# A change to a kernel

A Trainium2 kernel in Tile for eight cores. Each change is traced through the code before it is run; then its result is given, and at the end why.

## The reference

~~~python
import numpy as np
import jax
import jax.numpy as jnp
def _softmax(x, axis=-1):
    return jax.nn.softmax(x, axis=axis)
def _gelu(x):
    return jax.nn.gelu(x, approximate=True)
def _silu(x):
    return jax.nn.silu(x)
def _sigmoid(x):
    return jax.nn.sigmoid(x)
def _layernorm(x, axis=-1, eps=1e-05):
    m = jnp.mean(x, axis=axis, keepdims=True)
    v = jnp.var(x, axis=axis, keepdims=True)
    return (x - m) / jnp.sqrt(v + eps)
def _scatter_add(tgt, idx, src, axis=0):
    return tgt.at[idx].add(src)
def _segment_sum(src, seg, n):
    return jax.ops.segment_sum(src, seg, n)
kernel_name = 'mk_adj_resnorm_d1_adj_r2_c4870f'
def setup_float32(seed: int=0):
    np.random.seed(seed)
    _w = jnp.asarray
    def _rec_inputs():
        import jax
        import jax.numpy as jnp
        _gk = jax.random.key(0)
        x = -0.001547 + 1.001 * jax.random.normal(jax.random.fold_in(_gk, 1), (1354, 64), jnp.float32)
        _w = (1.0 + jnp.arange(1354, dtype=jnp.float32)) ** (-0.5)
        _w = _w / _w.mean()
        _pij = jnp.clip(0.0118168 * _w[:, None] * _w[None, :], 0.0, 1.0)
        _a = jax.random.uniform(jax.random.fold_in(_gk, 2), (1354, 1354)) < _pij
        _a = jnp.logical_or(_a, jnp.eye(1354, dtype=bool))
        _af = _a.astype(jnp.float32)
        _af = _af * jax.random.uniform(jax.random.fold_in(_gk, 3), (1354, 1354), jnp.float32, 0.05, 1)
        adj = _af
        return (x, adj)
    x, adj = _rec_inputs()
    def _L0_gnn_setup():
        import jax, jax.numpy as jnp
        import numpy as np
        def _laplacian(A):
            d = jnp.sum(A, axis=-1)
            dinv = 1.0 / jnp.sqrt(d)
            return A * dinv[:, None] * dinv[None, :]
        def _poly(A, theta):
            t = jax.nn.sigmoid(theta)
            N = A.shape[-1]
            P = jnp.eye(N, dtype=A.dtype)
            seg = P
            for i in range(theta.shape[0]):
                seg = seg @ A
                P = P + seg * t[i]
            return P
        key = jax.random.key(0)
        k1, k2, k3, k4 = jax.random.split(key, 4)
        N, DIN, DOUT, K_CHEB = (2048, 64, 64, 2)
        return {'x': jax.random.normal(k1, (N, DIN), dtype=jnp.float32), 'A': jax.random.uniform(k2, (N, N), dtype=jnp.float32), 'theta': jax.random.normal(k3, (K_CHEB,), dtype=jnp.float32), 'W': jax.random.normal(k4, (DOUT, DIN), dtype=jnp.float32) / np.float32(np.sqrt(DIN)), 'b': jnp.zeros((DOUT,), dtype=jnp.float32), 'k': 4}
    _L0_gnn_all = _L0_gnn_setup()
    _L0_gnn_in = {k: v for k, v in _L0_gnn_all.items() if k in ('theta', 'W', 'b')}
    del _L0_gnn_all
    return {'x': x, 'adj': adj, 'L0_gnn_theta': _L0_gnn_in['theta'], 'L0_gnn_W': _L0_gnn_in['W'], 'L0_gnn_b': _L0_gnn_in['b']}
def reference_float32(x, adj, L0_gnn_theta, L0_gnn_W, L0_gnn_b):
    import jax
    import jax.numpy as jnp
    def _L0_gnn_ref(x, A, theta, W, b, k):
        import jax, jax.numpy as jnp
        import numpy as np
        def _laplacian(A):
            d = jnp.sum(A, axis=-1)
            dinv = 1.0 / jnp.sqrt(d)
            return A * dinv[:, None] * dinv[None, :]
        def _poly(A, theta):
            t = jax.nn.sigmoid(theta)
            N = A.shape[-1]
            P = jnp.eye(N, dtype=A.dtype)
            seg = P
            for i in range(theta.shape[0]):
                seg = seg @ A
                P = P + seg * t[i]
            return P
        S = _laplacian(A)
        S = _poly(S, theta)
        S = _laplacian(S)
        rank = jnp.argsort(jnp.argsort(-S, axis=-1), axis=-1)
        mask = jnp.where(rank < k, jnp.float32(1.0), jnp.float32(0.0))
        S = S * mask
        x = S @ x
        return x @ W.T + b
    x = _layernorm(x + _L0_gnn_ref(x, adj, L0_gnn_theta, L0_gnn_W, L0_gnn_b, 4), axis=-1)
    return x
_drawn_inputs = setup_float32
def setup_float32(seed=0):
    import zlib
    import numpy as np
    out = dict(_drawn_inputs(seed))
    spreads = {'L0_gnn_b': (0.0, 0.1)}
    factors = {'L0_gnn_theta': 64.0}
    for name, (base, spread) in spreads.items():
        noise = np.random.default_rng([zlib.crc32(name.encode()), seed]).standard_normal(out[name].shape)
        drawn = base * np.exp(spread * noise) if base else spread * noise
        out[name] = jnp.asarray(drawn.astype(out[name].dtype))
    for name, factor in factors.items():
        out[name] = (out[name] * factor).astype(out[name].dtype)
    return out
def setup_inputs():
    return {k: jnp.asarray(v).astype(jnp.bfloat16) for k, v in setup_float32(0).items()}
def reference(**inputs):
    out = reference_float32(**{k: v.astype(jnp.float32) for k, v in inputs.items()})
    return jax.tree.map(lambda v: v.astype(jnp.bfloat16), out)
~~~

## The kernel

This version passes the check below.

~~~python
import numpy as np
import concourse.bass as bass
from concourse import mybir
BF = mybir.dt.bfloat16
F32 = mybir.dt.float32
ALU = mybir.AluOpType
ACTF = mybir.ActivationFunctionType
ET = mybir.EngineType
N = 1354
R = 170
NT = 11
NB = 11
HB = (80, 90)
HO = (0, 80)
def region(b, h):
    c, o = (b // 2, b % 2) if b < 6 else ((3, 0), (4, 0), (3, 1), (5, 0), (4, 1))[b - 6]
    return c, o * R + HO[h]
def col(t):
    return 10 if t == 10 else 2 * t if t < 5 else 2 * (t - 5) + 1
CH = [(0, 256), (256, 512), (512, 768), (768, 1024), (1024, 1280), (1280, N)]
def input_shard_spec():
    return {}
def kernel(tc, ins, outs):
    nc = tc.nc
    x, A, theta, W, bias, out = (
        ins["x"], ins["adj"], ins["L0_gnn_theta"], ins["L0_gnn_W"], ins["L0_gnn_b"], outs[0],
    )
    G8 = [list(range(8))]
    sync = mybir.DependencyInfo(mybir.DependencyClass.Sync, mybir.DependencyReason.DATA)
    tab = np.zeros((8, 128, 26), np.float32)
    for r in range(8):
        for m in range(16):
            tab[r, 16 * r + m, m] = 1.0
        for m in range(min(10, 74 - 10 * r)):
            tab[r, 10 * r + m, 16 + m] = 1.0
    tabd = nc.inline_tensor(tab.reshape(1024, 26), name="rank_rows")
    oned = nc.inline_tensor(np.ones((48, 1), np.float32), name="ones")
    pid = nc.sync.partition_id()
    apid = nc.scalar.partition_id()
    with tc.sbuf_pool(name="sb", bufs=1) as sb, tc.psum_pool(name="ps", bufs=2) as pp, tc.psum_pool(name="pT", bufs=1) as pT:
        def ps(shape, dt=F32):
            return pp.tile(shape, dt, tag="ps", name="ps")
        def st(shape, dt, name):
            return sb.tile(shape, dt, name=name)
        Aa = st([128, NT, N], BF, "Aa")
        own = st([96, 2, 128 * NT], BF, "own")
        ATf = st([128, NT * R + 48], BF, "ATf")
        Lf = st([128, NT * R + 48], BF, "Lf")
        AT = ATf[:, 0:NT * R].rearrange("p (t r) -> p t r", r=R)
        L = Lf[:, 0:NT * R].rearrange("p (t r) -> p t r", r=R)
        E = st([128, 26], F32, "E")
        Ed = st([128, 11, 16], F32, "Ed")
        junk = st([96, 2, N], BF, "junk")
        ident = st([128, 128], BF, "ident")
        idf = st([128, 128], F32, "idf")
        zz = st([128, 2 * R], BF, "zz")
        xj = st([128, 10, 64], BF, "xj")
        xl = st([74, 64], BF, "xl")
        xT = st([64, NB, 128], BF, "xT")
        cen = st([64, 64], BF, "cen")
        xW = st([128, NB, 64], BF, "xW")
        Wt = st([64, 64], BF, "Wt")
        WT = st([64, 64], BF, "WT")
        xo = st([96, 2, 64], BF, "xo")
        bb = st([96, 64], BF, "bb")
        xb = st([96, 2, 64], F32, "xb")
        xbm = st([96, 2], F32, "xbm")
        th = st([128, 2], BF, "th")
        tt = st([128, 2], F32, "tt")
        eps = st([96, 1], F32, "eps")
        warm = st([96, 1], F32, "warm")
        sg = [st([128, 2 * R], BF, f"sg{i}") for i in range(3)]
        Gh = [st([128, 2 * R + 48], BF, f"Gh{i}") for i in range(3)]
        xWh = st([128, 6, 64], BF, "xWh")
        xbc = st([96, 2, 64], F32, "xbc")
        sco = st([96, 2], F32, "sco")
        epb = st([96, 2], F32, "epb")
        W6 = (2 * R, 2 * R, 2 * R, 2 * R, 2 * R, R)
        Gt = [st([128, W6[i] + 80], F32, f"G{i}") for i in range(6)]
        St = [st([128, W6[i] + 48], BF, f"S{i}") for i in range(6)]
        dk = st([128, 11], F32, "dk")
        sel = st([66, 11], BF, "sel")
        lk = st([128, 11], F32, "lk")
        rd = st([128, 11], F32, "rd")
        u0 = st([128, 11, 1], BF, "u0")
        yk = st([128, 11], F32, "yk")
        u1 = st([128, 11, 2], BF, "u1")
        yo = st([96, 2], F32, "yo")
        wo = st([96, 2], F32, "wo")
        res = st([96, 2, 64], BF, "res")
        every = st([80, 16, 64], BF, "every")
        every10 = st([40, 2, 64], BF, "every10")
        dp = st([96, 2, 2], F32, "dp")
        dsum = st([96, 2], F32, "dsum")
        sdo = st([96, 2], F32, "sdo")
        sto = st([96, 2], F32, "sto")
        yt = st([96, 2], F32, "yt")
        co = st([96, 2], F32, "co")
        cj = st([128, 11], F32, "cj")
        e = st([128, 11], F32, "e")
        ic3 = st([128, 6, 11], BF, "ic3")
        icS = st([66, 128], BF, "icS")
        icT = st([66, 11, 128], BF, "icT")
        t8 = st([96, 2, 8], F32, "t8")
        top = st([96, 2, 15, 8], F32, "top")
        TT = st([128, 2, 3, 8, 32], F32, "TT")
        cand = st([128, 2, 3, 3, 8], F32, "cand")
        with tc.collective(replica_groups=G8, shared_outs=[dk[:], yk[:], cj[:], every[:], every10[:]], sems=5) as cc, \
                tc.manual_schedule(engines={ET.PE, ET.Activation, ET.DVE, ET.SP, ET.Pool}):
            s_d, s_y, s_w, s_o, s_p = cc.sems
            nc.vector.memset(eps[:], 1e-5)
            nc.scalar.dma_start(out=th[:], in_=theta[:].partition_broadcast(128))
            nc.scalar.activation(warm[:], eps[:], ACTF.Sigmoid)
            def own_rows(dst, src, eng, pid, eng1, r1):
                v = src[0:1280, :].rearrange("(b m) j -> b m j", m=128)
                ra = nc.s_assert_within(pid * 10 + 1280, 0, 1350)
                rb = nc.s_assert_within(pid * 10 + 1284 - ((pid + 1) >> 3) * 70, 0, 1348,
                                        skip_runtime_bounds_check_because="10 * rank + 1284, 70 less on rank 7")
                eng.dma_start(out=dst[0:80, 0], in_=v[0:5, bass.ds(pid * 16, 16), :])
                eng1.dma_start(out=dst[0:80, 1], in_=v[5:10, bass.ds(r1 * 16, 16), :])
                eng.dma_start(out=dst[80:84, 1], in_=src[bass.ds(ra, 4), :])
                eng.dma_start(out=dst[84:90, 1], in_=src[bass.ds(rb, 6), :])
            def load_rows(i, t0=0, t1=10, after=None):
                c0, c1 = CH[i]
                d = nc.sync.dma_start(out=Aa[:, t0:t1, c0:c1],
                                      in_=A[128 * t0:128 * t1, c0:c1].rearrange("(t p) j -> p t j", p=128))
                if after is not None:
                    tc.add_manual_dep(d.ins, after.ins.name, sync,
                                      reason="exchanges go ahead of the rows in the DMA queue")
            def load_last(i, after=None):
                c0, c1 = CH[i]
                d = nc.sync.dma_start(out=Aa[0:74, 10, c0:c1], in_=A[1280:N, c0:c1])
                if after is not None:
                    tc.add_manual_dep(d.ins, after.ins.name, sync,
                                      reason="exchanges go ahead of the rows in the DMA queue")
            own_rows(own[:, :, 0:N], A, nc.sync, pid, nc.scalar, apid)
            nc.sync.dma_start(out=xj[:], in_=x[0:1280, :].rearrange("(p b) f -> p b f", b=10))
            load_rows(0, 0, 7)
            nc.sync.dma_start(out=E[:], in_=tabd[bass.ds(pid * 128, 128), :])
            nc.gpsimd.memset(ident[:], 0.0)
            nc.gpsimd.affine_select(out=ident[:], in_=ident[:], compare_op=ALU.not_equal, fill=1.0, base=0,
                                    pattern=[[-1, 128]], channel_multiplier=1)
            nc.gpsimd.memset(yk[64:128, 10:11], 0.0)
            nc.gpsimd.memset(cj[64:128, 10:11], 1.0)
            nc.gpsimd.dma_start(out=dk[80:128, 10:11], in_=oned[:, :])
            nc.gpsimd.dma_start(out=xl[:], in_=x[1280:N, :])
            nc.gpsimd.dma_start(out=Wt[:], in_=W[:, :])
            nc.gpsimd.memset(cen[:], -1.0 / 64)
            nc.gpsimd.affine_select(out=cen[:], in_=cen[:], compare_op=ALU.not_equal, fill=1.0 - 1.0 / 64, base=0,
                                    pattern=[[-1, 64]], channel_multiplier=1)
            nc.vector.memset(zz[:], 0.0)
            nc.vector.memset(own[:, :, N:], 0.0)
            for i in range(4):
                nc.vector.memset(Gt[i][:, W6[i]:], 0.0)
            nc.vector.memset(Gt[3][:, R:R + 8], 0.0)
            nc.vector.memset(Gt[4][:], 0.0)
            nc.vector.memset(Gt[5][:], 0.0)
            for i in range(6):
                nc.vector.memset(St[i][:, W6[i]:], 0.0)
            for i in range(3):
                nc.vector.memset(Gh[i][:, 2 * R:], 0.0)
            nc.vector.memset(xo[:], 0.0)
            nc.vector.memset(dp[:], 0.5)
            nc.vector.memset(ATf[:, NT * R:], 0.0)
            nc.vector.memset(Lf[:, NT * R:], 0.0)
            nc.vector.memset(top[:], 0.0)
            nc.vector.memset(t8[:], 0.0)
            nc.vector.tensor_copy(idf[:], ident[:])
            nc.scalar.activation(tt[:], th[:], ACTF.Sigmoid)
            nc.scalar.activation(warm[:], eps[:], ACTF.Abs_reciprocal_sqrt)
            Tf = [pT.tile([128, 512], F32, tag=f"T{i}", name="T") for i in range(6)]
            Tb = [v[:, 0:2 * R] for v in Tf]
            def pair(v):
                return v.rearrange("p (o r) -> p o r", r=R)
            def t_zero(c):
                nc.tensor.matmul(Tb[c][:], zz[:, 0:128], zz[:], start=True, stop=False, skip_group_check=True)
            for c in (0, 1, 2, 3, 4, 5, 0, 1, 2, 3, 4):
                t_zero(c)
            gpid = nc.gpsimd.partition_id()
            def own_sum(h, k):
                m = HB[h]
                i = nc.vector.tensor_scalar(junk[0:m, h, 0:k], own[0:m, h, 0:k], 1.0, 0.0, ALU.mult, ALU.add,
                                            accum_out=dp[0:m, h, 0:1])
                nc.scalar.activation(junk[0:m, h, k:N], own[0:m, h, k:N], ACTF.Copy, accum_out=dp[0:m, h, 1:2])
                return i
            def own_t(h, pa, ts):
                m = HB[h]
                return [nc.tensor.transpose(pa[:, k, 0:m], own[0:m, h, 128 * t:128 * t + 128], ident[0:m, 0:m])
                        for k, t in enumerate(ts)]
            v0, v2, v3 = (Tb[c][:].bitcast(BF) for c in (0, 2, 3))
            pa0 = v3[:, 0:640].rearrange("p (t m) -> p t m", m=80)
            pa3 = v0[:, 0:240].rearrange("p (t m) -> p t m", m=80)
            pa2 = v0[:, 240:330].unsqueeze(1)
            px1 = v2[0:64, 0:256].rearrange("p (b n) -> p b n", n=128)
            pxl = v2[0:64, 256:330]
            own_sum(0, 900)
            own_t(0, pa0, range(8))
            own_t(0, pa3, range(8, 11))
            di = own_sum(1, 900)
            nc.vector.tensor_tensor(dsum[:], dp[:, :, 0], dp[:, :, 1], ALU.add)
            def share_rows(dst, src, sem):
                inc = cc.remote_dma_broadcast_einops(dst[:, 0:10], src[0:80, :], remote_sem=sem,
                                                     repeat="R (b s) f -> S (R s) (b f)", sizes={"s": 16, "b": 5})
                return inc + cc.remote_dma_broadcast_einops(dst[0:80, 10:11], src[80:90, 1:2], remote_sem=sem,
                                                            repeat="R s f -> S (R s) f", sizes={"s": 10})
            inc = share_rows(dk, dsum, s_d)
            cc.wait_inc(s_d, inc, acquire=[dk[:]])
            pa1 = ps([128, 10, 90], BF)
            oi = own_t(1, pa1, range(10))
            own_t(1, pa2, [10])
            nc.vector.tensor_copy(AT[:, 8:, 0:80], pa3)
            nc.vector.tensor_copy(AT[:, 10, 80:R], pa2[:, 0, :])
            nc.vector.tensor_copy(AT[:, 0:8, 0:80], pa0)
            nc.scalar.copy(AT[:, 5:10, 80:R], pa1[:, 5:10])
            nc.vector.tensor_copy(AT[:, 0:5, 80:R], pa1[:, 0:5])
            load_rows(0, 7, 10, oi[4])
            load_last(0)
            load_rows(1, 0, 5)
            xTv = xT[:, 0:10, :].rearrange("d b p -> d (b p)").rearrange("d (p b) -> d b p", b=10)
            px0 = ps([64, 8, 128], BF)
            for b in range(8, 10):
                nc.tensor.transpose(px1[:, b - 8, :], xj[:, b, :], ident[:])
            nc.tensor.transpose(pxl, xl[:], ident[0:74, 0:74])
            nc.scalar.copy(xTv[:, 8:10], px1)
            nc.scalar.copy(xT[:, 10, 0:74], pxl)
            for b in range(8):
                nc.tensor.transpose(px0[:, b, :], xj[:, b, :], ident[:])
            t_zero(3)
            t_zero(2)
            def t_init(c):
                o, i = ((pair(Tb[c][:]), AT[:, 2 * c:2 * c + 2, :]) if c < 3 else
                        (pair(Tb[c][:]), AT[:, 6:9:2, :] if c == 3 else AT[:, 7:11:3, :]) if c < 5 else
                        (Tb[5][:, 0:R], AT[:, 9, :]))
                nc.scalar.activation(o, i, ACTF.Copy, scale=tt[:, 0:1])
            def t_diag(*bs):
                c, o = region(bs[0], 0)
                o += 16 * bs[0]
                k = col(bs[0])
                if len(bs) == 1:
                    w = 16 if bs[0] < 10 else 10
                    v, d = Tb[c][:, o:o + w], Ed[:, k, 0:w]
                else:
                    w = region(bs[1], 0)[1] + 16 * bs[1] - o
                    v = Tf[c][:, o:o + 2 * w].rearrange("p (o w) -> p o w", w=w)[:, :, 0:16]
                    d = Ed[:, k:col(bs[1]) + 1:col(bs[1]) - k, :]
                nc.vector.tensor_tensor(v, v, d, ALU.add)
            nc.scalar.activation(u0[:, :, 0], dk[:], ACTF.Abs_reciprocal_sqrt)
            nc.scalar.activation(sdo[:], dsum[:], ACTF.Abs_reciprocal_sqrt)
            nc.vector.reciprocal(rd[:], dk[:])
            nc.scalar.activation(lk[:], rd[:], ACTF.Copy, scale=tt[:, 1:2])
            def scale_rows(eng, t):
                k = slice(col(t), col(t) + 1)
                if eng is nc.scalar:
                    nc.scalar.activation(L[:, t, :], AT[:, t, :], ACTF.Copy, scale=lk[:, k])
                elif eng is nc.gpsimd:
                    eng.tensor_scalar(L[:, t, :], AT[:, t, :], lk[:, k], None, ALU.mult)
                elif t < 2:
                    return eng.tensor_scalar(L[:, t, :], AT[:, t, :], rd[:, k], tt[:, 1:2], ALU.mult, ALU.mult)
                else:
                    return eng.tensor_scalar(L[:, t, :], AT[:, t, :], lk[:, k], None, ALU.mult)
            li = [scale_rows(nc.vector, t) for t in (0, 1, 2, 3, 4, 6, 10)]
            scale_rows(nc.gpsimd, 9)
            scale_rows(nc.scalar, 5)
            def matvec(pv, m, v):
                for h in range(2):
                    for t in range(NT):
                        o = t * R + HO[h]
                        nc.tensor.matmul(pv[:, h], m[:, o:o + 128], v[:, col(t)],
                                         start=False, stop=(t == NT - 1), skip_group_check=True)
            py = Tb[5][:, R:R + 2].unsqueeze(2)
            matvec(py, ATf, u0)
            nc.scalar.copy(yo[:].unsqueeze(2), py[0:96])
            scale_rows(nc.scalar, 8)
            scale_rows(nc.scalar, 7)
            inc = share_rows(yk, yo, s_y)
            cc.wait_inc(s_y, inc, acquire=[yk[:]])
            nc.gpsimd.tensor_tensor(Ed[:, 0:10], E[:, 0:16].unsqueeze(1).to_broadcast([128, 10, 16]),
                                    dk[:, 0:10].unsqueeze(2).to_broadcast([128, 10, 16]), ALU.mult)
            nc.gpsimd.tensor_tensor(Ed[:, 10, 0:10], E[:, 16:26], dk[:, 10:11].to_broadcast([128, 10]), ALU.mult)
            nc.gpsimd.memset(sel[:], 0.0)
            for z in range(6):
                nc.gpsimd.affine_select(out=sel[:], in_=sel[:], compare_op=ALU.not_equal, fill=1.0, base=-11 * z,
                                        pattern=[[-1, 11]], channel_multiplier=1)
            nc.vector.tensor_copy(u1[:, :, 0], yk[:])
            nc.vector.tensor_tensor(u1[:, :, 1], yk[:], u1[:, :, 0], ALU.subtract)
            nc.vector.tensor_tensor(sdo[:], sdo[:], dsum[:], ALU.mult)
            nc.vector.tensor_scalar(sto[:], sdo[:], tt[0:96, 0:1], None, ALU.mult)
            for h in range(2):
                nc.vector.scalar_tensor_tensor(yt[:, h:h + 1], yo[:, h:h + 1], sto[:, h:h + 1], dsum[:, h:h + 1], ALU.mult, ALU.add)
            load_rows(1, 5, 10, li[0])
            load_last(1)
            load_rows(2, 0, 5)
            load_rows(2, 5, 10)
            load_last(2)
            def block(b, ts=range(NT), h=None):
                n = 128 if b < 10 else 74
                c, o = region(b, h or 0)
                i0, i1 = (0, R) if h is None else (HO[h], HO[h] + HB[h])
                for t in ts:
                    k = 128 if t < 10 else 74
                    nc.tensor.matmul(Tb[c][0:n, o:o + i1 - i0], Aa[0:k, t, 128 * b:128 * b + n], L[0:k, t, i0:i1],
                                     start=(b == 0 and t == 0), stop=(t == NT - 1), skip_group_check=True)
            block(0, (0,))
            pw = ps([64, 64])
            nc.tensor.matmul(pw[:], Wt[:], cen[:], start=True, stop=True, skip_group_check=True)
            nc.scalar.copy(WT[:], pw[:])
            block(0, (1, 5, 2, 3, 9, 4, 8, 6, 10, 7))
            t_init(1)
            nc.scalar.copy(xTv[:, 0:8], px0[:])
            t_init(2)
            block(1, range(4))
            pz = Tb[5][:, R + 8:R + 12].rearrange("p (h z) -> p h z", z=2)
            matvec(pz, Lf, u1)
            block(1, range(4, NT))
            t_diag(2, 3)
            nc.vector.tensor_reduce(wo[:], pz[0:96], mybir.AxisListType.X, ALU.add)
            for h in range(2):
                wi = nc.vector.scalar_tensor_tensor(wo[:, h:h + 1], wo[:, h:h + 1], sdo[:, h:h + 1], yt[:, h:h + 1],
                                               ALU.mult, ALU.add)
            ci = nc.scalar.activation(co[:], wo[:], ACTF.Abs_reciprocal_sqrt)
            inc = share_rows(cj, co, s_w)
            nc.gpsimd.dma_start(out=bb[:], in_=bias[:].partition_broadcast(96))
            own_rows(xo, x, nc.gpsimd, gpid, nc.gpsimd, gpid)
            cc.wait_inc(s_w, inc, acquire=[cj[:]])
            load_rows(3, 0, 5, wi)
            load_rows(3, 5, 10)
            load_last(3)
            load_rows(4, 0, 5)
            load_rows(4, 5, 10)
            load_last(4)
            load_rows(5)
            load_last(5)
            t_init(3)
            t_init(4)
            t_diag(4)
            t_diag(5)
            nc.vector.scalar_tensor_tensor(pair(Tb[0][:]), AT[:, 0:2, :], tt[:, 0:1], pair(Tb[0][:]), ALU.mult, ALU.add)
            t_diag(0, 1)
            block(2)
            block(3)
            nc.vector.reciprocal(e[:], cj[:])
            nc.vector.tensor_scalar(e[:], e[:], -0.5, None, ALU.mult)
            for z in (0, 4):
                nc.vector.tensor_copy(ic3[:, z:z + 2], e[:].unsqueeze(1).to_broadcast([128, 2, 11]))
            nc.vector.tensor_tensor(ic3[:, 2:4], e[:].unsqueeze(1).to_broadcast([128, 2, 11]), ic3[:, 0:2], ALU.subtract)
            t_init(5)
            t_diag(6, 8)
            t_diag(7)
            t_diag(10)
            def xw(g):
                bs = range(0, 6) if g == 0 else range(6, NB)
                px = ps([128, 6, 64], F32)
                for b in bs:
                    n = 128 if b < 10 else 74
                    nc.tensor.matmul(px[0:n, b - bs[0], :], xT[:, b, 0:n], WT[:], start=True, stop=True,
                                     skip_group_check=True)
                return px
            def xw_copy(g, px):
                if g == 0:
                    nc.scalar.activation(xWh[:], px[:], ACTF.Copy, scale=0.5)
                else:
                    nc.scalar.copy(xW[:, 6:10, :], px[:, 0:4])
                    nc.scalar.copy(xW[0:74, 10, :], px[0:74, 4])
            def icvec():
                pi = ps([66, 128], BF)
                nc.tensor.transpose(pi[:], ic3[:].rearrange("p z c -> p (z c)"), ident[:])
                nc.scalar.copy(icS[:], pi[:])
            def evac(b, h=None):
                c, o = region(b, h or 0)
                n = 128 if b < 10 else 74
                w = R if h is None else HB[h]
                nc.scalar.activation(Gt[c][0:n, o:o + w], Tb[c][0:n, o:o + w], ACTF.Copy, scale=cj[0:n, col(b):col(b) + 1])
            F, Z = 1, 0
            def to_rows(dst, b, h):
                c, o = region(b, h)
                n = 128 if b < 10 else 74
                nc.tensor.matmul(dst, Gt[c][0:n, o:o + HB[h]], idf[0:n, 0:n], start=True, stop=True, is_transpose=True,
                                 skip_group_check=True)
            def squares(c):
                for h in range(2):
                    nc.vector.transpose(TT[:, h, :, 2 * c:2 * c + 2, :].rearrange("p c k b -> p k c b"),
                                        pair(Gt[c][:, HO[h]:HO[h] + 2 * R])[:, :, 0:96].rearrange("p k (c b) -> p k c b", b=32))
            def square(b, hs=(1, 0)):
                for h in hs:
                    c, o = region(b, h)
                    nc.vector.transpose(TT[:, h, :, b, :], Gt[c][:, o:o + 96].rearrange("p (c b) -> p c b", b=32))
            def square_max(p, hs=(1, 0), ks=range(3)):
                k0, k1 = ((0, 4), (4, 6), (6, 8))[p]
                for k in ks:
                    for h in hs:
                        nc.vector.max(cand[:, h, k, p, :], TT[:, h, k, k0:k1, :].rearrange("p k b -> p (k b)"))
            def gather_max():
                P, V, C = nc.gpsimd.tensor_copy, nc.vector.tensor_copy, nc.scalar.copy
                for k, cps in enumerate(((P, P, P, P), (C, C, P, P), (V, V, V, C))):
                    for q in range(4):
                        cps[q](top[32 * k:32 * k + 32, :, 3 * q:3 * q + 3, :], cand[32 * q:32 * q + 32, :, k])
            def centre_own(part):
                p = nc.gpsimd
                if part == 0:
                    p.tensor_tensor(sco[:], wo[:], co[:], ALU.mult)
                    p.tensor_scalar(epb[:], wo[:], 1e-5, None, ALU.mult)
                elif part == 1:
                    p.tensor_tensor(xb[:], xo[:], bb[:].unsqueeze(1).to_broadcast([96, 2, 64]), ALU.add)
                else:
                    p.tensor_scalar(xbm[:], xbm[:], -1.0 / 64, None, ALU.mult)
                    for h in (F, Z):
                        p.tensor_scalar(xbc[:, h], xb[:, h], xbm[:, h:h + 1], sco[:, h:h + 1], ALU.add, ALU.mult)
            def keep_warm(k):
                for c in range(k):
                    nc.tensor.matmul(Tb[c % 4][:], zz[:, 0:128], zz[:], start=False, stop=False, skip_group_check=True)
            def icmask(k0, k1):
                nc.gpsimd.tensor_tensor(icT[:, k0:k1], icS[:].unsqueeze(1).to_broadcast([66, k1 - k0, 128]),
                                        sel[:, k0:k1].unsqueeze(2).to_broadcast([66, k1 - k0, 128]), ALU.mult)
            pr = [None, None]
            def aggregate(b, src, xs, h, last, first=False):
                n = 128 if b < 10 else 74
                c, o = region(b, h)
                m = 128 if h == 0 or src is Gh else HB[h]
                nc.tensor.matmul(pr[h][0:m, :], src[c][0:n, o:o + m], xs[0:n, b, :],
                                 start=first, stop=last, skip_group_check=True)
            def early(h):
                m = HB[h]
                for b in range(6):
                    aggregate(b, Gh, xWh, h, False, b == 0 and h == F)
            def spare_rows(b, h, c):
                n = 128 if b < 10 else 74
                g, o = region(b, h)
                v = Tf[c][0:HB[h], 2 * R:2 * R + n]
                nc.tensor.matmul(v, Gt[g][0:n, o:o + HB[h]], idf[0:n, 0:n], start=False, stop=True, is_transpose=True,
                                 skip_group_check=True)
                return v
            def top_of(b, h, v):
                nc.vector.max(top[0:HB[h], h, b + 4, :], v)
            def top_final(h):
                k = 14 if h == F else 15
                nc.vector.max(t8[0:HB[h], h, :], top[0:HB[h], h, 0:k].rearrange("p c e -> p (c e)"))
            th3 = st([96, 2, 6, 11], BF, "th3")
            thT = st([66, R], BF, "thT")
            pt = [None, None]
            sq = st([96, 2, 64], F32, "sq")
            vs = st([96, 2], F32, "vs")
            rs = st([96, 2], F32, "rs")
            def threshold(h):
                m = HB[h]
                hi = t8[0:m, h, :].bitcast(BF)[:, 7:10:2]
                nc.vector.tensor_copy(th3[0:m, h, 0:4, :].rearrange("p (z v) c -> p z v c", v=2),
                                      hi.unsqueeze(1).unsqueeze(3).to_broadcast([m, 2, 2, 11]))
                nc.vector.tensor_tensor(th3[0:m, h, 4:6, :], t8[0:m, h, 3:5].unsqueeze(2).to_broadcast([m, 2, 11]),
                                        hi.unsqueeze(2).to_broadcast([m, 2, 11]), ALU.subtract)
            def threshold_row(h):
                pt[h] = Tf[2][0:66, 2 * R:2 * R + HB[h]] if h == F else Tf[2][0:66, 2 * R + 90:2 * R + 170]
                nc.tensor.matmul(pt[h], th3[0:HB[h], h, :, :].rearrange("p z c -> p (z c)"), ident[0:HB[h], 0:HB[h]],
                                 start=False, stop=True, skip_group_check=True)
            def threshold_copy(h):
                nc.scalar.copy(thT[:, HO[h]:HO[h] + HB[h]], pt[h][:, 0:HB[h]])
            def compare(h, bs):
                for b in bs:
                    c, o = region(b, h)
                    n = 128 if b < 10 else 74
                    nc.tensor.matmul(Tb[c][0:n, o:o + HB[h]], icT[:, col(b), 0:n], thT[:, HO[h]:HO[h] + HB[h]],
                                     start=False, stop=True, skip_group_check=True)
            def half(v, c, h):
                if c < 5:
                    return pair(v[c][:, 0:2 * R])[:, :, HO[h]:HO[h] + HB[h]]
                return v[c][:, HO[h]:HO[h] + HB[h]]
            def direct(c, h):
                nc.vector.scalar_tensor_tensor(half(St, c, h), half(Tb, c, h), 0.0, half(Gt, c, h), ALU.is_ge, ALU.mult)
            def sign(c, h):
                nc.scalar.activation(half(sg, c, h), half(Tb, c, h), ACTF.Sign)
            def signed(eng, c, h):
                eng.tensor_tensor(half(St, c, h), half(sg, c, h), half(Gh, c, h), ALU.mult)
            def own_part(h):
                m = HB[h]
                nc.tensor.matmul(pr[h], idf[0:m, :], xbc[0:m, h, :], start=False, stop=False, skip_group_check=True)
            def late(h, bs, last=True):
                for b in bs:
                    aggregate(b, St, xWh if b < 6 else xW, h, last and b == bs[-1])
            def normalise(h):
                m = HB[h]
                nc.scalar.activation(sq[0:m, h, :], pr[h][0:m], ACTF.Square, accum_out=vs[0:m, h:h + 1])
                nc.scalar.activation(rs[0:m, h:h + 1], vs[0:m, h:h + 1], ACTF.Abs_reciprocal_sqrt, bias=epb[0:m, h:h + 1],
                                     scale=1.0 / 64)
                if h == F:
                    nc.vector.tensor_scalar(res[0:m, h, :], pr[h][0:m], rs[0:m, h:h + 1], None, ALU.mult)
                else:
                    nc.scalar.activation(res[0:m, h, :], pr[h][0:m], ACTF.Copy, scale=rs[0:m, h:h + 1])
            for b in range(4):
                evac(b)
            block(4)
            squares(0)
            squares(1)
            square_max(0)
            t_diag(9)
            nc.scalar.copy(Gh[0][:, 0:2 * R], Gt[0][:, 0:2 * R])
            nc.scalar.copy(Gh[1][:, 0:2 * R], Gt[1][:, 0:2 * R])
            block(5)
            evac(4)
            evac(5)
            icvec()
            centre_own(0)
            icmask(0, 9)
            squares(2)
            square_max(1)
            block(6)
            evac(6)
            nc.scalar.copy(Gh[2][:, 0:2 * R], Gt[2][:, 0:2 * R])
            square(6)
            block(7)
            evac(7)
            square(7)
            square_max(2)
            block(8, range(0, 5), h=F)
            block(8, range(0, 5), h=Z)
            px0 = xw(0)
            block(8, range(5, NT), h=F)
            evac(8, F)
            block(9, h=F)
            evac(9, F)
            block(8, range(5, NT), h=Z)
            evac(8, Z)
            top_of(8, F, spare_rows(8, F, 1))
            centre_own(1)
            gather_max()
            nc.vector.tensor_reduce(xbm[:], xb[:], mybir.AxisListType.X, ALU.add)
            centre_own(2)
            icmask(9, 11)
            block(10, h=F)
            evac(10, F)
            block(9, h=Z)
            evac(9, Z)
            xw_copy(0, px0)
            pn = ps([96, 202])
            to_rows(pn[0:HB[F], 0:128], 9, F)
            to_rows(pn[0:HB[F], 128:202], 10, F)
            top_of(9, F, pn[0:HB[F], :])
            z8 = spare_rows(8, Z, 0)
            block(10, h=Z)
            evac(10, Z)
            top_of(8, Z, z8)
            top_final(F)
            threshold(F)
            z9 = spare_rows(9, Z, 5)
            top_of(9, Z, z9)
            pr[F] = ps([128, 64])
            early(F)
            own_part(F)
            z10 = spare_rows(10, Z, 4)
            threshold_row(F)
            threshold_copy(F)
            top_of(10, Z, z10)
            px1 = xw(1)
            xw_copy(1, px1)
            top_final(Z)
            threshold(Z)
            pr[Z] = Tf[5][:, R + 20:R + 84]
            early(Z)
            compare(F, (6, 8, 0, 1, 7, 10, 2, 3, 4, 5))
            threshold_row(Z)
            compare(F, (9,))
            own_part(Z)
            sign(0, F)
            signed(nc.gpsimd, 0, F)
            sign(1, F)
            threshold_copy(Z)
            sign(2, F)
            signed(nc.gpsimd, 2, F)
            direct(3, F)
            direct(4, F)
            direct(5, F)
            signed(nc.vector, 1, F)
            compare(Z, (6, 8, 0, 1, 7, 10, 9, 2, 3, 4, 5))
            sign(0, Z)
            signed(nc.gpsimd, 0, Z)
            direct(3, Z)
            sign(1, Z)
            sign(2, Z)
            direct(5, Z)
            direct(4, Z)
            signed(nc.vector, 1, Z)
            signed(nc.vector, 2, Z)
            late(F, (6, 8, 7, 10, 9, 2, 3, 0, 1), False)
            late(Z, (6, 8, 9), False)
            late(F, (4, 5))
            normalise(F)
            late(Z, (7, 10, 2, 3, 0, 1, 4, 5))
            normalise(Z)
            incs = [None, None]
            for h in (F, Z):
                incs[h] = cc.remote_dma_broadcast_einops(every[40 * h:40 * h + 40], res[0:80, h, :], remote_sem=(s_o, s_p)[h],
                                                         repeat="R (b s) f -> S (b R) s f", sizes={"s": 16, "b": 5})
                if h == 1:
                    incs[h] += cc.remote_dma_broadcast_einops(every10[:], res[80:90, h, :], remote_sem=s_p,
                                                              repeat="R (s r) f -> S (R s) r f", sizes={"s": 5})
            ov = out[0:1280, :].rearrange("(p r) f -> p (r f)", r=16)
            ev = every[:].rearrange("p s f -> p (s f)")
            ev10 = every10[:].rearrange("p s f -> p (s f)")
            cc.wait_inc(s_p, incs[1], acquire=[every[40:80], every10[:]])
            nc.sync.dma_start(out=ov[40:80], in_=ev[40:80])
            nc.gpsimd.dma_start(out=out[1280:N, :].rearrange("(p r) f -> p (r f)", r=2), in_=ev10[0:37])
            cc.wait_inc(s_o, incs[0], acquire=[every[0:40]])
            nc.sync.dma_start(out=ov[0:40], in_=ev[0:40])
~~~

## The check

Each version is built for the chip and then run in the instruction-level simulator with its race detector on. The run must end, and the outputs must be finite and agree with the reference within bounds. A version can fail by a data race, a semaphore race, a deadlock, NaN or inf, wrong values, a read of memory that it has not written, or a refusal by the build. The simulator fills memory that was never written with NaN and refuses most reads of bytes that still belong to an earlier tile. Tile gives a tile its slot at its first write; tiles of one tag take their slots in the order in which the code first writes them, while other ready work may be reordered; a deadlock over slots is found when the kernel is built. The race detector takes semaphore waits and drains, with what follows from them, as order. Queue order serves between TensorE's matmuls and transposes, except in the row-tile case below; on another engine it does not order a compute instruction's write after an earlier compute instruction's read, whatever the distance. It also counts as data races, when nothing orders them, two engines on one PSUM bank and 32-partition quadrant, reads included; two matmuls from different row tiles of one tiling mode into one bank and quadrant; and two Pool instructions in which different Q7 cores both read or both write the same 16 partitions, the cores being counted from each operand's start partition. A wait on an engine's compute instruction covers its earlier compute instructions. Most reads of SBUF or PSUM bytes last written under another tensor's name are refused, padding included.

## Change 1, to the kernel above

~~~diff
--- before.py
+++ after.py
@@ -54,9 +54,8 @@
         ident = st([128, 128], BF, "ident")
         idf = st([128, 128], F32, "idf")
         zz = st([128, 2 * R], BF, "zz")
-        xj = st([128, 10, 64], BF, "xj")
-        xl = st([74, 64], BF, "xl")
-        xT = st([64, NB, 128], BF, "xT")
+        xoT = st([64, 2, 90], BF, "xoT")
+        xwo = st([96, 2, 64], BF, "xwo")
         cen = st([64, 64], BF, "cen")
         xW = st([128, NB, 64], BF, "xW")
         Wt = st([64, 64], BF, "Wt")
@@ -71,7 +70,6 @@
         warm = st([96, 1], F32, "warm")
         sg = [st([128, 2 * R], BF, f"sg{i}") for i in range(3)]
         Gh = [st([128, 2 * R + 48], BF, f"Gh{i}") for i in range(3)]
-        xWh = st([128, 6, 64], BF, "xWh")
         xbc = st([96, 2, 64], F32, "xbc")
         sco = st([96, 2], F32, "sco")
         epb = st([96, 2], F32, "epb")
@@ -105,19 +103,16 @@
         top = st([96, 2, 15, 8], F32, "top")
         TT = st([128, 2, 3, 8, 32], F32, "TT")
         cand = st([128, 2, 3, 3, 8], F32, "cand")
-        with tc.collective(replica_groups=G8, shared_outs=[dk[:], yk[:], cj[:], every[:], every10[:]], sems=5) as cc, \
+        with tc.collective(replica_groups=G8, shared_outs=[dk[:], yk[:], cj[:], xW[:], every[:], every10[:]], sems=6) as cc, \
                 tc.manual_schedule(engines={ET.PE, ET.Activation, ET.DVE, ET.SP, ET.Pool}):
-            s_d, s_y, s_w, s_o, s_p = cc.sems
+            s_d, s_y, s_w, s_o, s_p, s_x = cc.sems
             nc.vector.memset(eps[:], 1e-5)
             nc.scalar.dma_start(out=th[:], in_=theta[:].partition_broadcast(128))
             nc.scalar.activation(warm[:], eps[:], ACTF.Sigmoid)
-            def own_rows(dst, src, eng, pid, eng1, r1):
-                v = src[0:1280, :].rearrange("(b m) j -> b m j", m=128)
+            def last_rows(dst, src, eng, pid):
                 ra = nc.s_assert_within(pid * 10 + 1280, 0, 1350)
                 rb = nc.s_assert_within(pid * 10 + 1284 - ((pid + 1) >> 3) * 70, 0, 1348,
                                         skip_runtime_bounds_check_because="10 * rank + 1284, 70 less on rank 7")
-                eng.dma_start(out=dst[0:80, 0], in_=v[0:5, bass.ds(pid * 16, 16), :])
-                eng1.dma_start(out=dst[0:80, 1], in_=v[5:10, bass.ds(r1 * 16, 16), :])
                 eng.dma_start(out=dst[80:84, 1], in_=src[bass.ds(ra, 4), :])
                 eng.dma_start(out=dst[84:90, 1], in_=src[bass.ds(rb, 6), :])
             def load_rows(i, t0=0, t1=10, after=None):
@@ -133,9 +128,14 @@
                 if after is not None:
                     tc.add_manual_dep(d.ins, after.ins.name, sync,
                                       reason="exchanges go ahead of the rows in the DMA queue")
-            own_rows(own[:, :, 0:N], A, nc.sync, pid, nc.scalar, apid)
-            nc.sync.dma_start(out=xj[:], in_=x[0:1280, :].rearrange("(p b) f -> p b f", b=10))
+            Av = A[0:1280, :].rearrange("(b m) j -> b m j", m=128)
+            nc.sync.dma_start(out=own[0:80, 0, 0:N], in_=Av[0:5, bass.ds(pid * 16, 16), :])
+            nc.scalar.dma_start(out=own[0:80, 1, 0:N], in_=Av[5:10, bass.ds(apid * 16, 16), :])
+            last_rows(own[:, :, 0:N], A, nc.sync, pid)
             load_rows(0, 0, 7)
+            xv = x[0:1280, :].rearrange("(b m) f -> b m f", m=128)
+            for h in range(2):
+                nc.sync.dma_start(out=xo[0:80, h], in_=xv[5 * h:5 * h + 5, bass.ds(pid * 16, 16)])
             nc.sync.dma_start(out=E[:], in_=tabd[bass.ds(pid * 128, 128), :])
             nc.gpsimd.memset(ident[:], 0.0)
             nc.gpsimd.affine_select(out=ident[:], in_=ident[:], compare_op=ALU.not_equal, fill=1.0, base=0,
@@ -143,8 +143,9 @@
             nc.gpsimd.memset(yk[64:128, 10:11], 0.0)
             nc.gpsimd.memset(cj[64:128, 10:11], 1.0)
             nc.gpsimd.dma_start(out=dk[80:128, 10:11], in_=oned[:, :])
-            nc.gpsimd.dma_start(out=xl[:], in_=x[1280:N, :])
             nc.gpsimd.dma_start(out=Wt[:], in_=W[:, :])
+            gpid = nc.gpsimd.partition_id()
+            last_rows(xo, x, nc.gpsimd, gpid)
             nc.gpsimd.memset(cen[:], -1.0 / 64)
             nc.gpsimd.affine_select(out=cen[:], in_=cen[:], compare_op=ALU.not_equal, fill=1.0 - 1.0 / 64, base=0,
                                     pattern=[[-1, 64]], channel_multiplier=1)
@@ -176,7 +177,6 @@
                 nc.tensor.matmul(Tb[c][:], zz[:, 0:128], zz[:], start=True, stop=False, skip_group_check=True)
             for c in (0, 1, 2, 3, 4, 5, 0, 1, 2, 3, 4):
                 t_zero(c)
-            gpid = nc.gpsimd.partition_id()
             def own_sum(h, k):
                 m = HB[h]
                 i = nc.vector.tensor_scalar(junk[0:m, h, 0:k], own[0:m, h, 0:k], 1.0, 0.0, ALU.mult, ALU.add,
@@ -191,8 +191,7 @@
             pa0 = v3[:, 0:640].rearrange("p (t m) -> p t m", m=80)
             pa3 = v0[:, 0:240].rearrange("p (t m) -> p t m", m=80)
             pa2 = v0[:, 240:330].unsqueeze(1)
-            px1 = v2[0:64, 0:256].rearrange("p (b n) -> p b n", n=128)
-            pxl = v2[0:64, 256:330]
+            pxo = v2[0:64, 0:180].rearrange("p (h n) -> p h n", n=90)
             own_sum(0, 900)
             own_t(0, pa0, range(8))
             own_t(0, pa3, range(8, 11))
@@ -216,15 +215,10 @@
             load_rows(0, 7, 10, oi[4])
             load_last(0)
             load_rows(1, 0, 5)
-            xTv = xT[:, 0:10, :].rearrange("d b p -> d (b p)").rearrange("d (p b) -> d b p", b=10)
-            px0 = ps([64, 8, 128], BF)
-            for b in range(8, 10):
-                nc.tensor.transpose(px1[:, b - 8, :], xj[:, b, :], ident[:])
-            nc.tensor.transpose(pxl, xl[:], ident[0:74, 0:74])
-            nc.scalar.copy(xTv[:, 8:10], px1)
-            nc.scalar.copy(xT[:, 10, 0:74], pxl)
-            for b in range(8):
-                nc.tensor.transpose(px0[:, b, :], xj[:, b, :], ident[:])
+            for h in range(2):
+                nc.tensor.transpose(pxo[:, h, 0:HB[h]], xo[0:HB[h], h, :], ident[0:HB[h], 0:HB[h]])
+            nc.scalar.copy(xoT[:, 0, 0:80], pxo[:, 0, 0:80])
+            nc.scalar.copy(xoT[:, 1], pxo[:, 1])
             t_zero(3)
             t_zero(2)
             def t_init(c):
@@ -306,21 +300,29 @@
             nc.scalar.copy(WT[:], pw[:])
             block(0, (1, 5, 2, 3, 9, 4, 8, 6, 10, 7))
             t_init(1)
-            nc.scalar.copy(xTv[:, 0:8], px0[:])
             t_init(2)
             block(1, range(4))
             pz = Tb[5][:, R + 8:R + 12].rearrange("p (h z) -> p h z", z=2)
             matvec(pz, Lf, u1)
+            pxw = ps([90, 2, 64])
+            for h in range(2):
+                nc.tensor.matmul(pxw[0:HB[h], h], xoT[:, h, 0:HB[h]], WT[:], start=True, stop=True, skip_group_check=True)
             block(1, range(4, NT))
             t_diag(2, 3)
             nc.vector.tensor_reduce(wo[:], pz[0:96], mybir.AxisListType.X, ALU.add)
             for h in range(2):
                 wi = nc.vector.scalar_tensor_tensor(wo[:, h:h + 1], wo[:, h:h + 1], sdo[:, h:h + 1], yt[:, h:h + 1],
                                                ALU.mult, ALU.add)
+            nc.scalar.copy(xwo[0:80, 0], pxw[0:80, 0])
+            nc.scalar.copy(xwo[0:90, 1], pxw[0:90, 1])
             ci = nc.scalar.activation(co[:], wo[:], ACTF.Abs_reciprocal_sqrt)
             inc = share_rows(cj, co, s_w)
+            incx = cc.remote_dma_broadcast_einops(xW[:, 0:10].rearrange("p c f -> p (c f)"),
+                                                  xwo[0:80].rearrange("p h f -> p (h f)"), remote_sem=s_x,
+                                                  repeat="R (b s) f -> S (R s) (b f)", sizes={"s": 16, "b": 5})
+            incx += cc.remote_dma_broadcast_einops(xW[0:80, 10], xwo[80:90, 1], remote_sem=s_x,
+                                                   repeat="R s f -> S (R s) f", sizes={"s": 10})
             nc.gpsimd.dma_start(out=bb[:], in_=bias[:].partition_broadcast(96))
-            own_rows(xo, x, nc.gpsimd, gpid, nc.gpsimd, gpid)
             cc.wait_inc(s_w, inc, acquire=[cj[:]])
             load_rows(3, 0, 5, wi)
             load_rows(3, 5, 10)
@@ -347,20 +349,6 @@
             t_diag(6, 8)
             t_diag(7)
             t_diag(10)
-            def xw(g):
-                bs = range(0, 6) if g == 0 else range(6, NB)
-                px = ps([128, 6, 64], F32)
-                for b in bs:
-                    n = 128 if b < 10 else 74
-                    nc.tensor.matmul(px[0:n, b - bs[0], :], xT[:, b, 0:n], WT[:], start=True, stop=True,
-                                     skip_group_check=True)
-                return px
-            def xw_copy(g, px):
-                if g == 0:
-                    nc.scalar.activation(xWh[:], px[:], ACTF.Copy, scale=0.5)
-                else:
-                    nc.scalar.copy(xW[:, 6:10, :], px[:, 0:4])
-                    nc.scalar.copy(xW[0:74, 10, :], px[0:74, 4])
             def icvec():
                 pi = ps([66, 128], BF)
                 nc.tensor.transpose(pi[:], ic3[:].rearrange("p z c -> p (z c)"), ident[:])
@@ -416,12 +404,12 @@
                 n = 128 if b < 10 else 74
                 c, o = region(b, h)
                 m = 128 if h == 0 or src is Gh else HB[h]
-                nc.tensor.matmul(pr[h][0:m, :], src[c][0:n, o:o + m], xs[0:n, b, :],
+                nc.tensor.matmul(pr[h][0:m, :], src[c][0:n, o:o + m], xs[0:n, col(b), :],
                                  start=first, stop=last, skip_group_check=True)
             def early(h):
                 m = HB[h]
                 for b in range(6):
-                    aggregate(b, Gh, xWh, h, False, b == 0 and h == F)
+                    aggregate(b, Gh, xW, h, False, b == 0)
             def spare_rows(b, h, c):
                 n = 128 if b < 10 else 74
                 g, o = region(b, h)
@@ -474,7 +462,7 @@
                 nc.tensor.matmul(pr[h], idf[0:m, :], xbc[0:m, h, :], start=False, stop=False, skip_group_check=True)
             def late(h, bs, last=True):
                 for b in bs:
-                    aggregate(b, St, xWh if b < 6 else xW, h, last and b == bs[-1])
+                    aggregate(b, St, xW, h, last and b == bs[-1])
             def normalise(h):
                 m = HB[h]
                 nc.scalar.activation(sq[0:m, h, :], pr[h][0:m], ACTF.Square, accum_out=vs[0:m, h:h + 1])
@@ -491,8 +479,8 @@
             squares(1)
             square_max(0)
             t_diag(9)
-            nc.scalar.copy(Gh[0][:, 0:2 * R], Gt[0][:, 0:2 * R])
-            nc.scalar.copy(Gh[1][:, 0:2 * R], Gt[1][:, 0:2 * R])
+            nc.scalar.activation(Gh[0][:, 0:2 * R], Gt[0][:, 0:2 * R], ACTF.Copy, scale=0.5)
+            nc.scalar.activation(Gh[1][:, 0:2 * R], Gt[1][:, 0:2 * R], ACTF.Copy, scale=0.5)
             block(5)
             evac(4)
             evac(5)
@@ -503,7 +491,7 @@
             square_max(1)
             block(6)
             evac(6)
-            nc.scalar.copy(Gh[2][:, 0:2 * R], Gt[2][:, 0:2 * R])
+            nc.scalar.activation(Gh[2][:, 0:2 * R], Gt[2][:, 0:2 * R], ACTF.Copy, scale=0.5)
             square(6)
             block(7)
             evac(7)
@@ -511,7 +499,6 @@
             square_max(2)
             block(8, range(0, 5), h=F)
             block(8, range(0, 5), h=Z)
-            px0 = xw(0)
             block(8, range(5, NT), h=F)
             evac(8, F)
             block(9, h=F)
@@ -528,7 +515,6 @@
             evac(10, F)
             block(9, h=Z)
             evac(9, Z)
-            xw_copy(0, px0)
             pn = ps([96, 202])
             to_rows(pn[0:HB[F], 0:128], 9, F)
             to_rows(pn[0:HB[F], 128:202], 10, F)
@@ -541,19 +527,18 @@
             threshold(F)
             z9 = spare_rows(9, Z, 5)
             top_of(9, Z, z9)
+            cc.wait_inc(s_x, incx, acquire=[xW[:]])
             pr[F] = ps([128, 64])
             early(F)
+            z10 = spare_rows(10, Z, 4)
             own_part(F)
-            z10 = spare_rows(10, Z, 4)
+            top_of(10, Z, z10)
             threshold_row(F)
             threshold_copy(F)
-            top_of(10, Z, z10)
-            px1 = xw(1)
-            xw_copy(1, px1)
+            pr[Z] = ps([128, 64])
+            early(Z)
             top_final(Z)
             threshold(Z)
-            pr[Z] = Tf[5][:, R + 20:R + 84]
-            early(Z)
             compare(F, (6, 8, 0, 1, 7, 10, 2, 3, 4, 5))
             threshold_row(Z)
             compare(F, (9,))
~~~

### Trace

1. Hunks in order.
 - Tiles: `xj`, `xl`, `xT`, `xWh` go; `xoT` [64,2,90] and `xwo` [96,2,64] BF come.
 - Collective: `xW[:]` joins `shared_outs`, `sems=6`, new `s_x`.
 - `own_rows` becomes `last_rows` (rows 80:84 and 84:90 only). The big row loads of `own` are written out. Two `xo[0:80, h]` loads go on the sync queue, and `last_rows(xo, ...)` goes on the Pool queue, with `gpid` moved up.
 - `pxo` in bank T2 replaces `px1`/`pxl`. Two transposes of `xo` and two copies into `xoT` replace the transposes of `xj`/`xl`.
 - `pxw` (tag `ps`), two matmuls, copies into `xwo`, and two remote broadcasts into `xW` on `s_x`. The late `own_rows(xo, ...)` goes.
 - `xw`/`xw_copy` go; `aggregate` indexes `xs` by `col(b)`; `early` starts both halves; `Gh` takes scale 0.5.
 - `cc.wait_inc(s_x, ...)` precedes `early(F)`; `pr[Z]` becomes a `ps` tile; a few orders shift.

2. Names. `gpid` is set by `gpid = nc.gpsimd.partition_id()` directly before `last_rows(xo, x, nc.gpsimd, gpid)`, and its old line is removed. `s_x` unpacks as the sixth of six. The names `px0`, `px1`, `xT` and `xWh` have no use left after the hunks. Nothing dangles.

3. Arithmetic of the half factor. Before, `xWh` carried 0.5 for b<6. Now `Gh` holds 0.5·G, `early` adds 0.5·G·xW, and `signed` gives St = sign·0.5·G. The sum is G·xW for sign +1 and 0 for −1. Regions c = 0, 1, 2 hold exactly b = 0..5, and `direct(3)`, `direct(4)`, `direct(5)` use the full `Gt` with the full `xW`. The factors agree.

4. Layout of the exchange. Does "R (b s) f -> S (R s) (b f)" land on `col(b)`? The source free size is 2·64 = 128 (h, f), so destination column = b·128 + h·64 + f, that is slot 2b+h. Block t = b+5h: t=0 → 0, t=4 → 8, t=5 → 1, t=9 → 9. `col` gives 0, 8, 1, 9. Row 16R+s is the row inside a 128-row block, since rank R holds `pid * 16` onwards. Block 10: `xW[0:80, 10]` gets 8·10 rows and the readers take n = 74. The index is right.

5. Writers of `xwo`. The remote source reads `xwo[0:80]` for both h and `xwo[80:90, 1]`. The copies write `xwo[0:80, 0]` and `xwo[0:90, 1]` from `pxw`, whose matmuls fill 80 and 90 partitions. All of it is covered. The second `start=True` in that bank clears bits but not data, as the Trainium skill's PSUM page says, and neither half accumulates.

6. The transposes into `pxo`. Output is bf16 in PSUM, and counts 80 and 90 are even. The second half starts at element 90, byte 180, a multiple of 4, so pairs stay in aligned words. `xoT[:, 0, 0:80]` and `xoT[:, 1]` are the only parts read later. The operand is legal; what the transposes read remains to be seen.

7. What does `xo` hold when the transposes read it? In program order the writers of `xo` are:
 - `nc.sync.dma_start(out=xo[0:80, h], in_=xv[...])` for h = 0, 1, right after `load_rows(0, 0, 7)`;
 - `last_rows(xo, x, nc.gpsimd, gpid)`, writing `dst[80:84, 1]` and `dst[84:90, 1]`, among the Pool set-up lines after `Wt`;
 - `nc.vector.memset(xo[:], 0.0)`, in the DVE set-up block, after `nc.vector.memset(Gh[i][:, 2 * R:], 0.0)`.
 In the former code the memset came first, and `own_rows(xo, ...)` followed much later, after the `s_w` broadcast. Now both loads are written above the memset.

8. Is the memset moved or dropped by some hunk? The hunk at old line 143 ends with the `cen` `affine_select` pattern and leaves an offset of +1. The next begins at old 176, new 177, also +1. The lines between, where `nc.vector.memset(xo[:], 0.0)` lies, are thus untouched, and the memset covers the whole tile.

9. Which order is enforced? The dependencies follow the order in which the instructions are traced. The memset overlaps earlier DMA writes, so it is a write after write and waits for those DMAs. The transposes come afterwards and wait for the memset. This is ordered, so there is no race; the final content is zero in all 96 partitions and both halves. No later line writes `xo`, because the late `own_rows(xo, ...)` was deleted.

10. Consequences with numbers. `pxo` = 0, hence `xoT` = 0, `pxw` = 0 and `xwo` = 0 on every rank. Every rank receives `xW` = 0 in the slots read, so `early` and `late` add 0. In `centre_own(1)`, `xb` = `xo` + `bb` = b alone. Then `xbc` = (b − mean b)·`sco`, and `normalise` yields (b − mean)/sqrt(var b + 1e-5), since `epb` is `wo`·1e-5 and `sco` is the root of `wo`. The bias has spread 0.1, so var b is near 0.01 and the result is finite. Every row of the output is then the same vector, while the reference needs layernorm(x + ...), with x of spread 1. The disagreement is gross.

11. Slots of tag `ps` (2): `pa1`, `pw`, `pxw`, `pi`, `pn`, `pr[F]`, `pr[Z]`. `pxw` takes `pa1`'s slot after the AT copies; `pi` takes `pw`'s after the `WT` copy; `pn` takes `pxw`'s after the `xwo` copies; `pr[F]` takes `pi`'s; `pr[Z]` takes `pn`'s after `top_of(9, F, ...)`, which sits earlier on DVE and waits only on `to_rows`. There is no cycle, and banks are 2 + 6 = 8.

12. `pr[Z]` used to rely on cleared bits in bank T5. Now `early(Z)` starts with `first` at b = 0 into its own bank, then `own_part(Z)` and `late(Z)` accumulate. `Gh` reads up to column 250+128 = 378 of 388, with the tail memset. This part is sound.

13. `wait_inc(s_x, incx, ...)`: the broadcasts depend on `WT`, `xoT` and PE work that waits for no `s_x`, so no rank blocks a peer. `xW` has no local writer left, so a peer's early write meets nothing. `xW[80:128, 10]` stays unwritten but only rows 0:74 are read. The new wait of the DVE memset on the `xo` DMAs delays DVE, yet those DMAs wait on nothing from DVE, so it ends.

14. Row tiles: the `pxw` matmuls have K = 64 starting at partition 0, both alike, alone in their bank. No conflict arises there.

15. Weighing. One certain fault stands: the retained `nc.vector.memset(xo[:], 0.0)` erases the loads now written before it, on every schedule, with order fully enforced and finite numbers throughout. Nothing seen stops the build or the run before the comparison. The forecast is finite output that is wrong in practically every row.

Verdict before the run: it gives wrong values (chance of passing: 4 in 100).

### Result

The version gave wrong values.

~~~text
AssertionError: relative error 1.337041e+00 > 2e-2
assert 1.3370414767814813 < 0.02
~~~

## Trying a fix

Steps 7 to 10 found this fault: the retained `nc.vector.memset(xo[:], 0.0)` erases loads now written above it. The output loses x entirely, hence relative error 1.337041 against 2e-2. The clearing must precede all `xo` loads; unloaded rows still need its zeros.

~~~diff
--- before.py
+++ after.py
@@ -108,4 +108,5 @@
             s_d, s_y, s_w, s_o, s_p, s_x = cc.sems
             nc.vector.memset(eps[:], 1e-5)
+            nc.vector.memset(xo[:], 0.0)
             nc.scalar.dma_start(out=th[:], in_=theta[:].partition_broadcast(128))
             nc.scalar.activation(warm[:], eps[:], ACTF.Sigmoid)
@@ -161,5 +162,4 @@
             for i in range(3):
                 nc.vector.memset(Gh[i][:, 2 * R:], 0.0)
-            nc.vector.memset(xo[:], 0.0)
             nc.vector.memset(dp[:], 0.5)
             nc.vector.memset(ATf[:, NT * R:], 0.0)
~~~

The four loads of `xo` now follow the memset and wait for it, so the transposes and `centre_own(1)` read real rows, with zeros in `xo[80:96, 0]` and `xo[90:96, 1]`. The memset waits on nothing, so no cycle arises. The remaining risk is a fault that the zeros hid: the slot order of `xW`, the 0.5 in `Gh`, or the exchange on `s_x`. Recounted, all three agree with their readers, and the earlier run reached the comparison without a race. Chance of passing: 93 in 100.

The patched version passed the check.

The run confirms that clearing `xo` before its loads is enough: the outputs agree with the reference within the bound, though the patched version was not run on a chip. The patch cures the fault. It keeps the whole change and only lets the four loads wait for one memset at the head of the DVE work. No other tile that the change loads earlier has a clear after its load.

## Why change 1 failed

Tile orders overlapping writes as the code writes them, so of a clear and a load on the same bytes the one written later decides the content. Before the change, the memset stood at the same place and was harmless, because `own_rows(xo, ...)` came after it; the change deleted that line.

The wrong order is in the program itself and fully enforced, so a chip would compute the same wrong rows (not run).

The trace in hindsight. The forecast was right, by the true cause. Steps 7 to 10 decided it: the order of `xo`'s writers, the check that no hunk moves the memset, and the zeros followed to the output. The offset count in step 8 holds, +1 on both sides of the gap. Steps 9 and 13 are right that the memset waits for the DMAs and that this ends. The first sentence of step 12 is false: the old `pr[Z]` lay in columns 190 to 253 of bank T5, inside the 340 columns that `t_zero(5)` had overwritten with zeros, which left their bits set, and no later `start=True` matmul goes to that bank, so it accumulated onto zeros instead of relying on cleared bits. The verdict does not rest on that sentence. The patched version's pass, with only the memset moved, settles the doubts closed in steps 3, 4, 11, 12, 13 and 14 for the simulator: scaling, slot mapping, `ps` slots, the start flags of `early`, the `s_x` exchange and the row tiles of `pxw`.

To carry over. When a change moves a tile's load earlier, list every writer of that tile in code order, clears in unchanged lines included, and check that no clear of the bytes that the load fills now stands between the load and their readers.
